# A change to a kernel

A Trainium2 kernel in raw Bass. Each change is traced through the code before it is run; then its result is given, and at the end why.

## The inputs

The reference program's inputs, by name, type and shape:

~~~text
L0_attn_x: float32 [8, 512, 256]
L0_attn_W_qkv: float32 [256, 768]
L0_attn_b_qkv: float32 [768]
L0_attn_W_proj: float32 [256, 256]
L0_attn_b_proj: float32 [256]
L0_ffn_gate_w: float32 [7, 256]
L0_ffn_expert_bias: float32 [7]
L0_ffn_sw1: float32 [256, 256]
L0_ffn_sb1: float32 [256]
L0_ffn_sw2: float32 [256, 256]
L0_ffn_sb2: float32 [256]
L0_ffn_rw1: float32 [7, 256, 256]
L0_ffn_rb1: float32 [7, 256]
L0_ffn_rw2: float32 [7, 256, 256]
L0_ffn_rb2: float32 [7, 256]
~~~

## The kernel

This version passes the check below. Parts that the changes do not touch are left out, as marked.

~~~python
from contextlib import ExitStack
import numpy as np
import concourse.bass as bass
from concourse import mybir
F32 = mybir.dt.float32
F32R = mybir.dt.float32r
U32 = mybir.dt.uint32
I32 = mybir.dt.int32
ALU = mybir.AluOpType
ACT = mybir.ActivationFunctionType
AX = mybir.AxisListType
P = 128
B, T, C = 8, 512, 256
HEADS = 16
DH = C // HEADS
TT = T // P
NT = B * TT
CH = C // P
TH = TT * HEADS
TC = TT * C
DIST = [0, 128, 256, 1, 2, 4, 8, 16, 32, 64]
ND = len(DIST)
WHOLE = 3
NSH = ND - WHOLE
COLUMN = [0, 8, 9, 1, 2, 3, 4, 5, 6, 7]
NEAR = 8
PIECES = {1: ((0, 112), (112, 15)), 2: ((0, 126),), 4: ((0, 112), (112, 12)), 8: ((0, 120),),
          16: ((0, 112),), 32: ((0, 96),), 64: ((0, 64),)}
E = 7
SHARED = E
EPS = 1e-5
SCALE = DH ** -0.5
TOK, WGT = C, C + 1
ROW = C + 2
RT = 70
SLOTS = RT * P
PACK = 7
XR = 8
KS = 4
VS = 4
GS = 2
BANKS = 5
YR = 4
PADS = 4
YLAG = 5
VLAG = 2
BIAS_ROWS = 2 * E + 4
assert RT >= 2 * NT + E - 1 and RT % PACK == 0
CONST = {}
_at = 0
for _name, _n in (("ident", P), ("mask", ND), ("before", P), ("ones", P),
                  ("edges", NT), ("tile_no", RT), ("nowhere", 1), ("rank0", E), ("expert", E),
                  ("token2", NT), ("row_expert", 1), ("row_hi", 1), ("row_lo", 1), ("octal", PACK),
                  ("minus_half", NT)):
    CONST[_name] = (_at, _n)
    _at += _n
NCONST = _at
def constants():
    c = np.zeros((P, NCONST), np.float32)
    p = np.arange(P)
    def put(name, v):
        at, n = CONST[name]
        c[:, at:at + n] = np.broadcast_to(np.asarray(v, np.float32), (P, n))
    put("ident", np.eye(P))
    far = np.zeros((P, ND))
    for i, d in enumerate(DIST):
        if d < P:
            far[:, COLUMN[i]] = np.where(p >= d, 0.0, -1e30)
    put("mask", far)
    put("before", p[:, None] < p[None, :])
    put("ones", np.ones((1, P)))
    put("edges", np.arange(NT)[None] * P)
    put("tile_no", np.arange(RT)[None])
    put("nowhere", np.full((1, 1), 2 * NT * P))
    put("rank0", (E - 1 - np.arange(E))[None])
    put("expert", np.arange(E)[None])
    put("token2", 2 * (np.arange(NT)[None] * P + p[:, None]))
    put("row_expert", np.where(p < 2 * E, p % E, np.where(p < 2 * E + 2, -1, np.where(p < BIAS_ROWS, -2, -3)))[:, None])
    put("row_hi", ((p < E) | (p == 2 * E) | (p == 2 * E + 2))[:, None])
    put("row_lo", (((p >= E) & (p < 2 * E)) | (p == 2 * E + 1) | (p == 2 * E + 3))[:, None])
    put("octal", 8.0 ** np.arange(PACK)[None])
    put("minus_half", np.full((1, NT), -0.5))
    return c
COST = dict(k=2, v=2, q=1, mix=0.5, proj=2, shup=1.7, shdn=2, tx=0.25, up=1, th=0.25, dn=1, yput=0, gsum=2.5)
def weave(main, fill, hold=0.0):
    total = sum(COST[s[0]] for s in fill) or 1
    out, done, n = [], 0.0, 0
    for i, s in enumerate(main):
        share = max(0.0, ((i + 1) / len(main) - hold) / (1 - hold))
        while n < len(fill) and done + COST[fill[n][0]] / 2 <= share * total:
            out.append(fill[n])
            done += COST[fill[n][0]]
            n += 1
        out.append(s)
    return out + fill[n:]
def tile_stages():
    out = []
    for i in range(RT + YLAG):
        if 0 <= i - YLAG < RT:
            out.append(("yput", i - YLAG))
        if 0 <= i - 3 < RT:
            out.append(("dn", i - 3))
        if 0 <= i - 2 < RT:
            out.append(("th", i - 2))
        if 0 <= i - 1 < RT:
            out.append(("up", i - 1))
        if i < RT:
            out.append(("tx", i))
    return out
TILES_AT = {2: 14, 3: 14, 4: 14, 5: 14, 6: 14}
INPUTS_AT = {3: 2, 4: 2, 5: 2, 6: 2}
SCATTERS_AT = {0: 22, 1: 42}
ENDS_AT = {7: 3, 8: 6}
def shared(b):
    return [("shup", b, 0), ("shup", b, 1), ("shdn", b, 0), ("shdn", b, 1)]
def combines():
    out = [("gload", b) for b in range(GS)]
    for b in range(B + 1):
        out += [("gsum", b, 0), ("gsum", b, 1)] if b < B else []
        out += [("comb", b - 1), ("store", b - 1)] if b else []
        out += [("gload", b - 1 + GS)] if b and b - 1 + GS < B else []
    return out
def attention(b):
    s = [("smul", b, 0)] if b < B else []
    for i in range(ND):
        if b < B:
            s += [("smul", b, i + 1)] if i + 1 < ND else []
            s += [("sred", b, i)]
            n = b * NSH + i - WHOLE + KS
            if i >= WHOLE and n < B * NSH:
                s += [("kshift", n // NSH, n % NSH + WHOLE)]
        if b == B or 0 < b and i < ND - 2:
            s += pv(b - 1, i)
    if b < B:
        s += [("sm1", b)]
    if 0 < b < B:
        s += pv(b - 1, ND - 2) + pv(b - 1, ND - 1)
    if b < B:
        s += [("sm2", b)]
    return s
def pv(b, i):
    n = b * NSH + i - WHOLE + VS - VLAG
    return [("pv", b, i)] + ([("vshift", n // NSH, n % NSH + WHOLE)] if i >= WHOLE and VS <= n < B * NSH else [])
def plan():
    s = []
    for b in range(B + 2):
        s += [("stat", b)] if b < B else []
        s += [("norm", b - 1), ("txn", b - 1, 0), ("txn", b - 1, 1)] if 0 <= b - 1 < B else []
        s += [("log", b - 2)] if 0 <= b - 2 < B else []
        s += [("tables",)] if b == B else []
    s += [("route",), ("k", 0, 0), ("k", 0, 1)] + [("q", 0, t) for t in range(TT)] + [("rcount", 0), ("rcount", 1)]
    s += [("kshift", 0, WHOLE + i) for i in range(KS)]
    s += shared(0)[:2] + [("rexp",)] + shared(0)[2:]
    s += [("v", 0, 0), ("v", 0, 1)] + shared(1) + [("vshift", 0, WHOLE + i) for i in range(VS)]
    tiles = tile_stages()
    ends = combines()
    inputs = list(range(B))
    scatters = [("scat", n) for n in range(2 * NT)]
    for b in range(B + 1):
        fill = []
        if b == 0:
            fill += [("k", 1, 0), ("k", 1, 1)] + shared(2) + shared(3) + shared(4)
        elif b < B:
            fill += [("v", b, 0), ("v", b, 1)]
        if b == 1:
            fill += shared(5) + shared(6) + shared(7)
        if 0 < b < B - 1:
            fill += [("k", b + 1, 0), ("k", b + 1, 1)]
        if b >= 2:
            fill += [("mix", b - 2, 0), ("mix", b - 2, 1), ("proj", b - 2, 0), ("proj", b - 2, 1)]
        n = TILES_AT.get(b, 0) * 5
        if b == B - 2:
            n = len(tiles)
        mine, tiles = tiles[:n], tiles[n:]
        if mine:
            step = max(1, len(mine) // (len(fill) + 1))
            merged = []
            for i, f in enumerate(fill):
                merged += mine[i * step:(i + 1) * step] + [f]
            fill = merged + mine[len(fill) * step:]
        main = attention(b)
        n = SCATTERS_AT.get(b, 0)
        if n:
            sc, scatters = scatters[:n], scatters[n:]
            per = -(-n // len(main))
            main = [x for i, st in enumerate(main) for x in [st] + sc[i * per:(i + 1) * per]] + sc[len(main) * per:]
        n = INPUTS_AT.get(b, 0)
        if n:
            main[len(main) // 2:len(main) // 2] = [("xload", inputs.pop(0)) for _ in range(n)]
        n = ENDS_AT.get(b, 0)
        if n:
            early = ends.index(("store", n - 1)) + 1
            early, ends = ends[:early], ends[early:]
            while ends and ends[0][0] == "gload":
                early.append(ends.pop(0))
            at = -(-len(main) // (len(early) + 1))
            main = [x for i in range(len(early) + 1) for x in main[i * at:(i + 1) * at] + early[i:i + 1]]
        w = weave(main, fill, 0.75 if b == 2 else 0.0)
        if b < B - 1:
            at = w.index(("sm1", b))
            w[at:at] = [("q", b + 1, t) for t in range(TT)]
        s += w
        if b == 1:
            s += scatters + [("tload", m) for m in range(XR)]
    s += [("mix", B - 1, 0), ("mix", B - 1, 1), ("proj", B - 1, 0), ("proj", B - 1, 1)]
    s += ends
    return s
PLAN = plan()
assert len(set(PLAN)) == len(PLAN)
def counted(kinds):
    return {s: n for n, s in enumerate(x for x in PLAN if x[0] in kinds)}
FILLS = counted(("txn", "rcount", "k", "v", "mix", "proj", "shup", "shdn", "tx", "up", "th", "dn", "gsum"))
DVE_ADDS = {0}
def build(nc, x, w_qkv, w_proj, bias_rows, gate_t, expert_bias, w1, w2, sb1, consts, out, slots_dram, routed_dram, shared_dram):
    x_b = x.rearrange("b (t p) c -> b p t c", p=P)
    out_b = out.rearrange("b (t p) c -> b p t c", p=P)
    shared_b = shared_dram.rearrange("(b t p) c -> b p t c", p=P, t=TT)
    routed_b = routed_dram.rearrange("(b t p k) c -> b p t (k c)", p=P, t=TT, k=2)
    slots_t = slots_dram.rearrange("(j p) c -> j p c", p=P)
    with ExitStack() as ctx:
        def sb(name, shape, dt=F32):
            return ctx.enter_context(nc.sbuf_tensor(name, shape, dt))
        def bank(name, n=1):
            return ctx.enter_context(nc.psum_tensor(name, [P, 512 * n], F32))
        def sem(name):
            return ctx.enter_context(nc.semaphore(name))
        def flat(t):
            names = " ".join("abcd"[:len(t.shape) - 1])
            return t.rearrange(f"p {names} -> p ({names})")
        rows = sb("rows", [P, NT, ROW])
        xnt = sb("xnt", [P, B, CH * T])
        w1_e, w2_e = sb("w1_e", [P, E + 1, CH, C]), sb("w2_e", [P, E + 1, CH, C])
        wqkv = sb("wqkv", [P, CH, 3 * C])
        wp = sb("wp", [P, CH, C])
        cst = sb("cst", [P, NCONST])
        bs1 = sb("bs1", [P, CH])
# ... lines 237 to 239 left out
        dense_pick, qkv_pick = sb("dense_pick", [P, P], F32R), sb("qkv_pick", [P, P], F32R)
        kbuf = [sb(f"k{i}", [P, TT + 1, C]) for i in range(2)]
        vbuf = [sb(f"v{i}", [P, TT + 1, C]) for i in range(2)]
        kslot = [sb(f"kslot{i}", [P, TC]) for i in range(KS)]
        vslots = sb("vslots", [P, VS, TC])
        prod = [sb("prod_a", [P, TC]), sb("prod_b", [P, (TT - 1) * C])]
        part = [None, sb("part_a", [P, (TT - 1) * C]), sb("part_b", [P, (TT - 2) * C])]
        acc = [sb(f"acc{i}", [P, TT, C]) for i in range(2)]
        sco = sb("sco", [P, TH, ND])
        ex = sb("ex", [P, TH, ND])
        prb_far = sb("prb_far", [P, TH, ND - NEAR])
        red = sb("red", [P, 3, TH])
        mixt = sb("mixt", [P, CH, T])
# ... lines 253 to 267 left out
        rows_f = rows[:].rearrange("p a b -> p (a b)")
        vs_f = vslots[:].rearrange("p a b -> p (a b)")
        rk = [vs_f[:, i * 256:(i + 1) * 256] for i in range(8)]
        je = vs_f[:, 2048:2048 + RT * E].rearrange("p (j e) -> p j e", e=E)
        bias_in = kslot[0][0:BIAS_ROWS, 0:3 * C]
        bias_tmp = kslot[1][0:BIAS_ROWS, 0:3 * C]
        w1_f, w2_f = flat(w1_e[:]), flat(w2_e[:])
        zpad = vs_f[:, 2600:2600 + PADS * ROW].rearrange("p (a n) -> p a n", a=PADS)
        def comb(b):
            n = b % GS
            return (w1_f[:, n * 2 * TC:(n + 1) * 2 * TC].rearrange("p (t k c) -> p t k c", t=TT, k=2),
                    w2_f[:, n * TC:(n + 1) * TC], w2_f[:, (GS + n) * TC:(GS + n + 1) * TC],
                    rows_f[:, b * TC:(b + 1) * TC])
        def k(name):
            at, n = CONST[name]
            return cst[:, at:at + n]
        ident = k("ident")
        q_ps = bank("q_ps", 2)
# ... lines 286 to 290 left out
        small_in, bias_got, wqkv_in, wp_in, ws_in, experts_in = map(
            sem, ("small_in", "bias_got", "wqkv_in", "wp_in", "ws_in", "experts_in"))
        zeroed, pad_made, tok_made, filled = map(sem, ("zeroed", "pad_made", "tok_made", "filled"))
        dve_done, bias_made = sem("dve_done"), sem("bias_made")
        stat_done, mv_done, eps_added, rstd_done, nb_done, norm_done = map(
            sem, ("stat_done", "mv_done", "eps_added", "rstd_done", "nb_done", "norm_done"))
        log_done, lg_done = sem("log_done"), sem("lg_done")
        rank_done, gap_done, exp_done, route_done = map(sem, ("rank_done", "gap_done", "exp_done", "route_done"))
        scat = [sem(f"scat{i}") for i in range(4)]
        w2_put = sem("w2_put")
        d_full = [sem(f"d_full{i}") for i in range(BANKS)]
        d_free = [sem(f"d_free{i}") for i in range(BANKS)]
        q_done = sem("q_done")
        k_in = [sem(f"k_in{i}") for i in range(KS)]
        v_in = [sem(f"v_in{i}") for i in range(VS)]
        smul_done, sred_done, masked, maxed, shifted, exped, summed, inverted, normed = map(
            sem, ("smul_done", "sred_done", "masked", "maxed", "shifted", "exped", "summed", "inverted", "normed"))
        pv_done, pv_added = sem("pv_done"), sem("pv_added")
        sh_out = [sem("sh_out0"), sem("sh_out1")]
        xs_in = [sem(f"xs_in{i}") for i in range(XR)]
        y_out = [sem(f"y_out{i}") for i in range(YR)]
        g_in = [sem(f"g_in{i}") for i in range(B)]
        xo_in = [sem(f"xo_in{i}") for i in range(B)]
        sg_done, o_made = sem("sg_done"), sem("o_made")
        o_out = [sem(f"o_out{i}") for i in range(GS)]
        def full(eng, stage):
            n = FILLS[stage]
            eng.wait_ge(d_full[n % BANKS], n // BANKS + 1)
            return bank_d[n % BANKS], d_free[n % BANKS]
        def drained(eng, *stages):
            for stage in stages:
                n = FILLS[stage]
                eng.wait_ge(d_free[n % BANKS], n // BANKS + 1)
        def y_landed(eng, m):
            for j in range(min(YR, m + 1)):
                eng.wait_ge(y_out[j], 16 * ((m - j) // YR + 1))
        def ring(i, b):
            return b * NSH + i - WHOLE
        def landed(fills, n, size):
            return 16 * sum(len(PIECES[DIST[WHOLE + j % NSH]]) + 1 for j in range(n % size, n + 1, size))
        def near(b, i):
            return i < WHOLE
        block = ctx.enter_context(nc.Block())
        @block.sync
        def _(sp):
            def load_x(b):
                sp.dma_start(rows[:, b * TT:(b + 1) * TT, 0:C], x_b[b]).then_inc(x_in[b], 16)
            load_x(0)
            sp.dma_start(cst[:], consts).then_inc(cst_in, 16)
            load_x(1)
            sp.dma_start(bs1[:], sb1).then_inc(small_in, 16)
            sp.dma_start(gate[:], gate_t.rearrange("(c p) e -> p c e", p=P)).then_inc(small_in, 16)
            sp.dma_start(ebias[:], expert_bias.rearrange("(a e) -> a e", a=1).to_broadcast([P, E])).then_inc(small_in, 16)
            sp.dma_start(bias_in, bias_rows).then_inc(bias_got, 16)
            for b in range(2, B):
                load_x(b)
            sp.dma_start(wqkv[:], w_qkv.rearrange("(c p) n -> p c n", p=P)).then_inc(wqkv_in, 16)
            for raw, dst in ((w1, w1_e), (w2, w2_e)):
                sp.dma_start(dst[:, SHARED], raw[SHARED].rearrange("(c p) n -> p c n", p=P)).then_inc(ws_in, 16)
            sp.dma_start(wp[:], w_proj.rearrange("(c p) n -> p c n", p=P)).then_inc(wp_in, 16)
            sp.wait_ge(pad_made, 2)
            whole = RT // PADS * PADS
            sp.dma_start(slots_dram[0:whole * P].rearrange("(j p a) c -> p j (a c)", p=P, a=PADS),
                         flat(zpad).rearrange("p (j n) -> p j n", j=1).to_broadcast([P, whole // PADS, PADS * ROW]))\
                .then_inc(filled, 16)
            sp.dma_start(slots_dram[whole * P:].rearrange("(p a) c -> p (a c)", a=PADS),
                         flat(zpad[0:(RT - whole) * P // PADS])).then_inc(filled, 16)
            for raw, dst in ((w1, w1_e), (w2, w2_e)):
                sp.dma_start(dst[:, 0:E], raw[0:E].rearrange("e (c p) n -> p e c n", p=P)).then_inc(experts_in, 16)
            def shift(dst, src, d, signal):
                for at, n in PIECES[d]:
                    sp.dma_start(dst[d + at:d + at + n, :], flat(src[at:at + n, 1:TT + 1, :])).then_inc(signal, 16)
                sp.dma_start(dst[0:d, :], flat(src[P - d:P, 0:TT, :])).then_inc(signal, 16)
            def load_tile(m):
                if m >= XR:
                    sp.wait_ge(y_out[(m - XR) % YR], 16 * ((m - XR) // YR + 1))
                sp.dma_start(xs[:, m % XR, :], slots_t[m]).then_inc(xs_in[m % XR], 16)
            for kind, *a in PLAN:
                if kind == "kshift":
                    b, i = a
                    n = ring(i, b)
                    drained(sp, ("k", b, 0), ("k", b, 1))
                    if b == 0:
                        sp.wait_ge(zeroed, 2)
                        sp.wait_ge(bias_made, 2)
                    if n >= KS:
                        m = n - KS
                        sp.wait_ge(sred_done, m // NSH * ND + m % NSH + WHOLE + 1)
                    shift(kslot[n % KS], kbuf[b % 2], DIST[i], k_in[n % KS])
                if kind == "vshift":
                    b, i = a
                    n = ring(i, b)
                    drained(sp, ("v", b, 0), ("v", b, 1))
                    if b == 0:
                        sp.wait_ge(zeroed, 2)
                        sp.wait_ge(route_done, 1)
                        sp.wait_ge(filled, 32)
                    if n >= VS:
                        m = n - VS
                        sp.wait_ge(pv_added, m // NSH * (ND - 1) + m % NSH + WHOLE)
                    shift(vslots[:, n % VS, :], vbuf[b % 2], DIST[i], v_in[n % VS])
                if kind == "shdn":
                    b, j = a
                    drained(sp, ("shdn", b, j))
                    sp.dma_start(shared_b[b, :, 2 * j:2 * j + 2, :], shb[j].rearrange("p (t c) -> p t c", c=C))\
                        .then_inc(sh_out[j], 16)
                if kind == "tload":
                    m = a[0]
                    if m == 0:
                        for j in range(4):
                            sp.wait_ge(scat[j], 16 * NT // 2)
                    load_tile(m)
                if kind == "xload":
                    sp.dma_start(comb(a[0])[3].rearrange("p (t c) -> p t c", c=C), x_b[a[0]]).then_inc(xo_in[a[0]], 16)
                if kind == "gload":
                    b = a[0]
                    if b == 0:
                        y_landed(sp, RT - 1)
                    if b >= GS:
                        drained(sp, ("gsum", b - GS, 0), ("gsum", b - GS, 1))
                    y, sh, g, xo = comb(b)
                    sp.dma_start(y.rearrange("p t k c -> p t (k c)"), routed_b[b]).then_inc(g_in[b], 16)
                    sp.dma_start(sh.rearrange("p (t c) -> p t c", c=C), shared_b[b]).then_inc(g_in[b], 16)
                if kind == "store":
                    b = a[0]
                    sp.wait_ge(o_made, b + 1)
                    sp.dma_start(out_b[b], comb(b)[2].rearrange("p (t c) -> p t c", c=C)).then_inc(o_out[b % GS], 16)
                if kind == "yput" and a[0] >= 2 and a[0] - 2 + XR < RT:
                    load_tile(a[0] - 2 + XR)
            for j in range(GS):
                sp.wait_ge(o_out[j], 16 * B // GS)
        @block.gpsimd
        def _(pool):
            pool.memset(zpad, 0.0).then_inc(pad_made, 1)
            pool.wait_ge(cst_in, 16)
            pool.wait_ge(pad_made, 1)
            pool.tensor_copy(zpad[:, :, TOK:TOK + 1].rearrange("p t a -> p (t a)").bitcast(U32),
                             k("nowhere").to_broadcast([P, PADS])).then_inc(pad_made, 1)
            for i in range(2):
                pool.memset(kbuf[i][:, 0, :], 0.0)
                pool.memset(vbuf[i][:, 0, :], 0.0).then_inc(zeroed, 1)
            pool.tensor_copy(rows[:, :, TOK:TOK + 1].rearrange("p t a -> p (t a)").bitcast(U32), k("token2"))\
                .then_inc(tok_made, 1)
            def scatter(n):
                j, t = divmod(n, NT)
                if n == 0:
                    pool.wait_ge(filled, 32)
                    pool.wait_ge(norm_done, NT)
                    pool.wait_ge(route_done, 1)
                    pool.wait_ge(tok_made, 1)
                if j == 1 and t % (NT // 2) == 0:
                    h = t // (NT // 2)
                    pool.wait_ge(scat[h], 16 * NT // 2)
                    pool.tensor_copy(rows[:, t:t + NT // 2, WGT:WGT + 1].rearrange("p t a -> p (t a)"),
                                     weight[:, 1, t:t + NT // 2]).then_inc(w2_put, 1)
                    pool.tensor_scalar(rows[:, t:t + NT // 2, TOK:TOK + 1].rearrange("p t a -> p (t a)").bitcast(U32),
                                       k("token2")[:, t:t + NT // 2], 1.0, None, ALU.add).then_inc(w2_put, 1)
                    pool.wait_ge(w2_put, 2 * h + 2)
                pool.indirect_dma_start(slots_dram, bass.IndirectOffsetOnAxis(ap=where[:, j, t:t + 1], axis=0),
                                        rows[:, t, :], None, bounds_check=SLOTS - 1, oob_is_err=False)\
                    .then_inc(scat[2 * j + t // (NT // 2)], 16)
            for kind, *a in PLAN:
                if kind == "norm":
                    b = a[0]
                    part_of = slice(b * TT, (b + 1) * TT)
                    pool.wait_ge(mv_done, (b + 1) * TT)
                    pool.tensor_scalar(rstd[:, 0, part_of], mv[:, part_of, 1], EPS, None, ALU.add).then_inc(eps_added, 1)
                    pool.wait_ge(eps_added, b + 1)
                    pool.tensor_tensor(rstd[:, 1, part_of], rstd[:, 0, part_of], k("minus_half")[:, part_of], ALU.pow)\
                        .then_inc(rstd_done, 1)
                if kind == "scat":
                    scatter(a[0])
                if kind == "pv" and a[1] and a[0] not in DVE_ADDS:
                    b, i = a
                    lo = DIST[i] if i < WHOLE else 0
                    pool.wait_ge(pv_done, b * ND + i + 1)
                    pool.wait_ge(pv_added, b * (ND - 1) + i - 1)
                    src = part[i] if i < WHOLE else vslots[:, ring(i, b) % VS, :]
                    dst = flat(acc[b % 2][:])[:, lo // P * C:]
                    pool.tensor_tensor(dst, dst, src[:], ALU.add).then_inc(pv_added, 1)
                if kind == "yput":
                    m = a[0]
                    drained(pool, ("dn", m))
                    pool.indirect_dma_start(
                        routed_dram, bass.IndirectOffsetOnAxis(ap=xs[:, m % XR, TOK:TOK + 1].bitcast(U32), axis=0),
                        ys[:, m % YR, :], None, bounds_check=2 * NT * P - 1, oob_is_err=False)\
                        .then_inc(y_out[m % YR], 16)
        @block.scalar
        def _(act):
            act.wait_ge(small_in, 48)
            for stage in PLAN:
                kind, *a = stage
                if kind == "norm":
                    b = a[0]
                    act.wait_ge(nb_done, b + 1)
                    for t in range(b * TT, (b + 1) * TT):
                        act.activation(rows[:, t, 0:C], rows[:, t, 0:C], ACT.Identity, bias=rstd[:, 2, t:t + 1],
                                       scale=rstd[:, 1, t:t + 1]).then_inc(norm_done, 1)
                if kind == "txn":
                    b, c = a
                    src, free = full(act, stage)
                    act.activation(xnt[:, b, c * T:(c + 1) * T], src[:], ACT.Copy).then_inc(free, 1)
                if kind == "rexp":
                    act.wait_ge(gap_done, 1)
                    act.activation(weight[:, 1, :], rk[7][:, 0:NT], ACT.Exp).then_inc(exp_done, 1)
                if kind == "k":
                    b, j = a
                    src, free = full(act, stage)
                    if b >= 2:
                        act.wait_ge(sred_done, ND * (b - 1))
                    act.activation(flat(kbuf[b % 2][:, 1 + 2 * j:3 + 2 * j, :]), src[:], ACT.Copy).then_inc(free, 1)
                if kind == "v":
                    b, j = a
                    src, free = full(act, stage)
                    if b >= 2:
                        act.wait_ge(pv_done, ND * (b - 1))
                    act.activation(flat(vbuf[b % 2][:, 1 + 2 * j:3 + 2 * j, :]), src[:], ACT.Copy).then_inc(free, 1)
                if kind == "shup":
                    b, i = a
                    src, free = full(act, stage)
                    act.activation(hs[:, i], src[:], ACT.Gelu, bias=bs1[:, i:i + 1]).then_inc(free, 1)
                if kind == "shdn":
                    b, j = a
                    src, free = full(act, stage)
                    if b:
                        act.wait_ge(sh_out[j], 16 * b)
                    act.activation(shb[j], src[:], ACT.Copy).then_inc(free, 1)
                if kind == "sm1":
                    b = a[0]
                    act.wait_ge(shifted, b + 1)
                    act.activation(ex[:], ex[:], ACT.Exp, scale=SCALE).then_inc(exped, 1)
                if kind == "mix":
                    b, c = a
                    src, free = full(act, stage)
                    act.activation(mixt[:, c], src[:], ACT.Copy).then_inc(free, 1)
                if kind == "proj":
                    b, j = a
                    src, free = full(act, stage)
                    act.activation(xnt[:, b, j * T:(j + 1) * T], src[:], ACT.Copy).then_inc(free, 1)
                if kind == "tx":
                    m = a[0]
# ... lines 532 to 543 left out
                if kind == "dn":
                    m = a[0]
                    src, free = full(act, stage)
                    if m >= YR:
                        act.wait_ge(y_out[m % YR], 16 * (m // YR))
                    elif m < 2:
                        act.wait_ge(sh_out[1], 16 * B)
                    act.activation(ys[:, m % YR], src[:, 0:C], ACT.Copy, scale=xs[:, m % XR, WGT:WGT + 1]).then_inc(free, 1)
                if kind == "gsum":
                    b, j = a
                    src, free = full(act, stage)
                    if b >= GS and j == 0:
                        act.wait_ge(o_out[b % GS], 16 * (b // GS))
                    act.activation(comb(b)[2][:, j * T:(j + 1) * T], src[:], ACT.Silu).then_inc(free, 1)
        @block.vector
        def _(dve):
            count = [0]
            def step(ins):
                count[0] += 1
                ins.then_inc(dve_done, 1)
                dve.wait_ge(dve_done, count[0])
            def bias_tables():
# ... lines 566 to 572 left out
                dve.scalar_tensor_tensor(hi, hi.bitcast(F32), k("row_hi")[0:BIAS_ROWS], bias_tmp, ALU.mult, ALU.add)\
                    .then_inc(bias_made, 1)
                step(dve.tensor_scalar(kslot[2][:, 0:P], k("ones"), k("row_expert"), None, ALU.mult))
                step(dve.tensor_scalar(dense_pick[:], kslot[2][:, 0:P], -1.0, None, ALU.is_equal))
                dve.tensor_scalar(qkv_pick[:], kslot[2][:, 0:P], -2.0, None, ALU.is_equal).then_inc(bias_made, 1)
                dve.memset(sco[:], -1e30)
            def route():
# ... lines 580 to 584 left out
                def te(a):
                    return a[:, 0:NT * E].rearrange("p (t e) -> p t e", e=E)
                def row_e(a):
                    return a.rearrange("p (a e) -> p a e", a=1).to_broadcast([P, NT, E])
                rank, win, sel1, sel2, slot, tmp, total = map(te, rk[0:7])
                small = rk[7]
# ... lines 591 to 600 left out
                step(dve.tensor_reduce(weight[:, 1, :], tmp, AX.X, ALU.add))
                step(dve.tensor_reduce(weight[:, 0, :], lg[:], AX.X, ALU.max))
                dve.tensor_tensor(small[:, 0:NT], weight[:, 1, :], weight[:, 0, :], ALU.subtract).then_inc(gap_done, 1)
                ones_sum, free = full(dve, ("rcount", 1))
# ... lines 605 to 631 left out
                step(dve.tensor_reduce(tile_ef[:], je, AX.X, ALU.add))
                step(dve.tensor_scalar(tile_ef[:], tile_ef[:], float(E - 1), None, ALU.min))
                packed = rk[0][0:1, 0:RT].rearrange("p (a n) -> p a n", n=PACK)
                step(dve.tensor_tensor(packed, tile_ef[0:1, :].rearrange("p (a n) -> p a n", n=PACK),
# ... lines 636 to 645 left out
            def over_heads(a):
                return a.rearrange("p (h a) -> p h a", a=1)
            def score_product(b, i):
                if i < WHOLE:
                    return prod[i % 2][:, 0:TC - DIST[i] // P * C]
                return kslot[ring(i, b) % KS][:]
            for kind, *a in PLAN:
                if kind == "stat":
# ... lines 654 to 670 left out
                if kind == "smul":
                    b, i = a
                    lo = DIST[i] // P * C if i < WHOLE else 0
                    if i == 0:
                        dve.wait_ge(q_done, TT * (b + 1))
                        drained(dve, ("k", b, 0), ("k", b, 1))
                    if i < WHOLE:
                        used = b * ND + i - 1 if i == 2 else (b - 1) * ND + WHOLE - i
                        if used > 0:
                            dve.wait_ge(sred_done, used)
                        src = flat(kbuf[b % 2][:])[:, C:C + TC - lo]
                    else:
                        n = ring(i, b)
                        dve.wait_ge(k_in[n % KS], landed(PIECES, n, KS))
                        src = kslot[n % KS][:]
                    dve.tensor_tensor(score_product(b, i), q_ps[:, lo:TC], src, ALU.mult).then_inc(smul_done, 1)
                if kind == "sred":
                    b, i = a
                    first = DIST[i] // P * HEADS if i < WHOLE else 0
                    dve.wait_ge(smul_done, b * ND + i + 1)
                    dve.tensor_reduce(sco[:, first:TH, COLUMN[i]],
                                      score_product(b, i).rearrange("p (h n) -> p h n", n=DH), AX.X, ALU.add)\
                        .then_inc(sred_done, 1)
                if kind == "sm1":
                    b = a[0]
                    dve.wait_ge(sred_done, ND * (b + 1))
                    dve.tensor_tensor(sco[:, 0:HEADS, :], sco[:, 0:HEADS, :],
                                      k("mask").rearrange("p (a d) -> p a d", a=1).to_broadcast([P, HEADS, ND]), ALU.add)\
                        .then_inc(masked, 1)
                    dve.wait_ge(masked, b + 1)
                    dve.tensor_reduce(red[:, 0], sco[:], AX.X, ALU.max).then_inc(maxed, 1)
                    dve.wait_ge(maxed, b + 1)
                    dve.tensor_tensor(ex[:], sco[:], over_heads(red[:, 0]).to_broadcast([P, TH, ND]), ALU.subtract)\
                        .then_inc(shifted, 1)
                if kind == "sm2":
# ... lines 706 to 713 left out
                    if b:
                        dve.wait_ge(pv_added, (b - 1) * (ND - 1) + 2)
                    dve.tensor_tensor(prb_far[:], ex[:, :, NEAR:ND], inv.to_broadcast([P, TH, ND - NEAR]), ALU.mult)\
                        .then_inc(normed, 1)
                if kind == "pv":
                    b, i = a
                    first = DIST[i] // P * HEADS if i < WHOLE else 0
                    if i == 0:
                        dve.wait_ge(normed, 2 * b + 2)
                        drained(dve, ("v", b, 0), ("v", b, 1))
                    p = prb[:, :, COLUMN[i]] if COLUMN[i] < NEAR else prb_far[:, first:TH, COLUMN[i] - NEAR]
                    p = p.rearrange("p (h a) -> p h a", a=1).to_broadcast([P, TH - first, DH])
                    if i < WHOLE:
                        src = flat(vbuf[b % 2][:])[:, C:C + (TH - first) * DH]
                        if i == 0:
                            if b >= 2:
                                drained(dve, ("mix", b - 2, 0), ("mix", b - 2, 1))
                            dst = flat(acc[b % 2][:])
                        else:
                            if b:
                                dve.wait_ge(pv_added, (b - 1) * (ND - 1) + i)
                            dst = part[i][:]
                    else:
                        n = ring(i, b)
                        dve.wait_ge(v_in[n % VS], landed(PIECES, n, VS))
                        src = dst = vslots[:, n % VS, :]
                    dve.tensor_tensor(dst.rearrange("p (h n) -> p h n", n=DH), src.rearrange("p (h n) -> p h n", n=DH),
                                      p, ALU.mult).then_inc(pv_done, 1)
                    if b in DVE_ADDS and i:
                        lo = DIST[i] if i < WHOLE else 0
                        dve.wait_ge(pv_done, b * ND + i + 1)
                        dve.wait_ge(pv_added, b * (ND - 1) + i - 1)
                        to = flat(acc[b % 2][:])[:, lo // P * C:]
                        dve.tensor_tensor(to, to, dst, ALU.add).then_inc(pv_added, 1)
                if kind == "comb":
                    b = a[0]
                    y, sh, g, xo = comb(b)
                    drained(dve, ("gsum", b, 0), ("gsum", b, 1), ("proj", b, 0), ("proj", b, 1))
                    dve.wait_ge(xo_in[b], 16)
                    dve.tensor_tensor(g, g, xnt[:, b, :], ALU.mult).then_inc(sg_done, 1)
# ... lines 754 to 756 left out
        def _(pe):
            pe.wait_ge(cst_in, 16)
            def take(stage):
                n = FILLS[stage]
                if n >= BANKS:
                    pe.wait_ge(d_free[n % BANKS], n // BANKS)
                return bank_d[n % BANKS], d_full[n % BANKS]
            def tokens(o, left, right, pick, bias):
                pe.matmul(o, pick, bias, start=True, stop=False)
                for c in range(CH):
                    mm = pe.matmul(o, left(c), right(c), start=False, stop=c == CH - 1)
                return mm
            experts = {}
            for stage in PLAN:
# ... lines 771 to 778 left out
                if kind == "log":
                    b = a[0]
                    if b == 0:
                        pe.wait_ge(small_in, 48)
                    drained(pe, ("txn", b, 0), ("txn", b, 1))
                    for t in range(TT):
                        for c in range(CH):
# ... lines 786 to 794 left out
                if kind in ("k", "v"):
                    b, j = a
                    at = C if kind == "k" else 2 * C
                    dst, fullsem = take(stage)
                    if stage == ("k", 0, 0):
                        pe.wait_ge(wqkv_in, 16)
                        pe.wait_ge(bias_made, 2)
                    for n in range(2):
                        t = 2 * j + n
                        mm = tokens(dst[:, n * C:(n + 1) * C], lambda c: xnt[:, b, c * T + t * P:c * T + (t + 1) * P],
                                    lambda c: wqkv[:, c, at:at + C], qkv_pick[:], brow[:, at:at + C])
                    mm.then_inc(fullsem, 1)
                if kind == "q":
                    b, t = a
                    if b:
                        pe.wait_ge(smul_done, b * ND)
                    else:
                        pe.wait_ge(lg_done, 1)
                    tokens(q_ps[:, t * C:(t + 1) * C], lambda c: xnt[:, b, c * T + t * P:c * T + (t + 1) * P],
# ... lines 814 to 823 left out
                if kind == "shdn":
                    b, j = a
                    dst, fullsem = take(stage)
                    drained(pe, ("shup", b, 0), ("shup", b, 1))
                    for n in range(2):
                        t = 2 * j + n
# ... lines 830 to 832 left out
                if kind == "mix":
                    b, c = a
                    dst, fullsem = take(stage)
                    pe.wait_ge(pv_added, (ND - 1) * (b + 1))
                    for t in range(TT):
                        mm = pe.transpose(dst[:, t * P:(t + 1) * P], acc[b % 2][:, t, c * P:(c + 1) * P], ident)
                    mm.then_inc(fullsem, 1)
                if kind == "proj":
# ... lines 841 to 843 left out
                    dst, fullsem = take(stage)
                    drained(pe, ("mix", b, 0), ("mix", b, 1))
                    for n in range(2):
                        t = 2 * j + n
# ... lines 848 to 872 left out
                if kind == "th":
                    m = a[0]
                    drained(pe, ("up", m))
                    dst, fullsem = take(stage)
                    for c in range(CH):
                        mm = pe.transpose(dst[:, c * P:(c + 1) * P], hr[:, m % 2, c * P:(c + 1) * P], ident)
                    mm.then_inc(fullsem, 1)
                if kind == "up":
                    m = a[0]
                    drained(pe, ("tx", m))
                    dst, fullsem = take(stage)
                    tokens(dst[:, 0:C], lambda c: xs_t[:, m % 2, c * P:(c + 1) * P],
                           lambda c: w1_e[:, bass.ds(experts[m], 1), c, :].rearrange("p a n -> p (a n)"),
                           tile_row[:, m:m + 1].to_broadcast([P, P]), brow[:, 0:C]).then_inc(fullsem, 1)
                if kind == "dn":
                    m = a[0]
                    drained(pe, ("th", m))
                    dst, fullsem = take(stage)
                    tokens(dst[:, 0:C], lambda c: hr_t[:, m % 2, c * P:(c + 1) * P],
                           lambda c: w2_e[:, bass.ds(experts[m], 1), c, :].rearrange("p a n -> p (a n)"),
                           tile_row[:, m:m + 1].to_broadcast([P, P]), brow[:, C:2 * C]).then_inc(fullsem, 1)
def kernel(L0_attn_x, L0_attn_W_qkv, L0_attn_b_qkv, L0_attn_W_proj, L0_attn_b_proj, L0_ffn_gate_w,
# ... lines 895 to 912 left out
    for name, v in a.items():
        arrays[f"in_{name}"] = np.ascontiguousarray(v)
        args[name] = nc.dram_tensor(f"in_{name}", v.shape, F32, kind="ExternalInput").ap()
    args["out"] = nc.dram_tensor("out_x", (B, T, C), F32, kind="ExternalOutput").ap()
    args["slots_dram"] = nc.dram_tensor("slots", (SLOTS, ROW), F32, kind="Internal").ap()
    args["routed_dram"] = nc.dram_tensor("routed", (2 * NT * P, C), F32, kind="Internal").ap()
    args["shared_dram"] = nc.dram_tensor("shared", (NT * P, C), F32, kind="Internal").ap()
    build(nc, **args)
    r = run_bass_kernel_spmd(nc, [arrays], core_ids=[0])
    return r.results[0]["out_x"]
~~~

## The check

Each version is built for the chip and then run in the instruction-level simulator with its race detector on. The run must end, and the outputs must be finite and agree with the reference within bounds. A version can fail by a data race, a semaphore race, a deadlock, NaN or inf, wrong values, a read of memory that it has not written, or a refusal by the build. The simulator fills memory that was never written with NaN and refuses most reads of bytes that still belong to an earlier tile.

## Change 1, to the kernel above

~~~diff
--- before.py
+++ after.py
@@ -328,8 +328,10 @@
             return b * NSH + i - WHOLE
         def landed(fills, n, size):
             return 16 * sum(len(PIECES[DIST[WHOLE + j % NSH]]) + 1 for j in range(n % size, n + 1, size))
-        def near(b, i):
-            return i < WHOLE
+        def shift(eng, dst, src, d, signal):
+            for at, n in PIECES[d]:
+                eng.dma_start(dst[d + at:d + at + n, :], flat(src[at:at + n, 1:TT + 1, :])).then_inc(signal, 16)
+            eng.dma_start(dst[0:d, :], flat(src[P - d:P, 0:TT, :])).then_inc(signal, 16)
         block = ctx.enter_context(nc.Block())
         @block.sync
         def _(sp):
@@ -357,26 +359,11 @@
                          flat(zpad[0:(RT - whole) * P // PADS])).then_inc(filled, 16)
             for raw, dst in ((w1, w1_e), (w2, w2_e)):
                 sp.dma_start(dst[:, 0:E], raw[0:E].rearrange("e (c p) n -> p e c n", p=P)).then_inc(experts_in, 16)
-            def shift(dst, src, d, signal):
-                for at, n in PIECES[d]:
-                    sp.dma_start(dst[d + at:d + at + n, :], flat(src[at:at + n, 1:TT + 1, :])).then_inc(signal, 16)
-                sp.dma_start(dst[0:d, :], flat(src[P - d:P, 0:TT, :])).then_inc(signal, 16)
             def load_tile(m):
                 if m >= XR:
                     sp.wait_ge(y_out[(m - XR) % YR], 16 * ((m - XR) // YR + 1))
                 sp.dma_start(xs[:, m % XR, :], slots_t[m]).then_inc(xs_in[m % XR], 16)
             for kind, *a in PLAN:
-                if kind == "kshift":
-                    b, i = a
-                    n = ring(i, b)
-                    drained(sp, ("k", b, 0), ("k", b, 1))
-                    if b == 0:
-                        sp.wait_ge(zeroed, 2)
-                        sp.wait_ge(bias_made, 2)
-                    if n >= KS:
-                        m = n - KS
-                        sp.wait_ge(sred_done, m // NSH * ND + m % NSH + WHOLE + 1)
-                    shift(kslot[n % KS], kbuf[b % 2], DIST[i], k_in[n % KS])
                 if kind == "vshift":
                     b, i = a
                     n = ring(i, b)
@@ -388,7 +375,7 @@
                     if n >= VS:
                         m = n - VS
                         sp.wait_ge(pv_added, m // NSH * (ND - 1) + m % NSH + WHOLE)
-                    shift(vslots[:, n % VS, :], vbuf[b % 2], DIST[i], v_in[n % VS])
+                    shift(sp, vslots[:, n % VS, :], vbuf[b % 2], DIST[i], v_in[n % VS])
                 if kind == "shdn":
                     b, j = a
                     drained(sp, ("shdn", b, j))
@@ -490,6 +477,17 @@
                     b, c = a
                     src, free = full(act, stage)
                     act.activation(xnt[:, b, c * T:(c + 1) * T], src[:], ACT.Copy).then_inc(free, 1)
+                if kind == "kshift":
+                    b, i = a
+                    n = ring(i, b)
+                    drained(act, ("k", b, 0), ("k", b, 1))
+                    if b == 0:
+                        act.wait_ge(zeroed, 2)
+                        act.wait_ge(bias_made, 2)
+                    if n >= KS:
+                        m = n - KS
+                        act.wait_ge(sred_done, m // NSH * ND + m % NSH + WHOLE + 1)
+                    shift(act, kslot[n % KS], kbuf[b % 2], DIST[i], k_in[n % KS])
                 if kind == "rexp":
                     act.wait_ge(gap_done, 1)
                     act.activation(weight[:, 1, :], rk[7][:, 0:NT], ACT.Exp).then_inc(exp_done, 1)
~~~

### Trace

**Step 1. The diff, hunk by hunk.**
- Hunk 1: `near(b, i)` goes and `shift(eng, dst, src, d, signal)` is defined at build scope. It issues the piece DMAs and the wrap DMA on `eng`.
- Hunk 2: the SP-local `shift` goes. So does SP's `kshift` branch, with its waits on `d_free` (through `drained`), `zeroed`, `bias_made` and `sred_done`. It touches `kslot`, `kbuf` and `k_in`.
- Hunk 3: SP's `vshift` calls `shift(sp, ...)`. It touches `vslots`, `vbuf` and `v_in`.
- Hunk 4: the scalar block gains the `kshift` branch with the same four kinds of wait, on `act`, placed at the plan position of `kshift`.

**Step 2. Names and legality.** Is `near` still needed? No printed line calls it; the left-out parts cannot be checked. `shift` is closed over by both blocks, and its body matches the old one with `sp` replaced by `eng`. A DMA issued from ACT is HWDGE in the Trainium skill's DMA page, the same as from SP. These are plain fp32 SBUF-to-SBUF copies with no cast or transpose, so the operands are legal. For d = 1 the pieces cover rows 1 to 112, 113 to 127, and the wrap row 0, each starting at dim 0. Nothing changes in shape.

**Step 3. The `vshift` hunk.** It is still issued by SP with `drained(sp, ("v", b, 0), ("v", b, 1))`, the `b == 0` waits and `pv_added`. Did it lean on the removed `kshift` waits? Its source `vbuf` pad row is covered by its own `zeroed` wait, and the `vslots` scratch by `route_done` and `filled`. Its own printed waits protect both buffers.

**Step 4. Other SP operations after the removed waits.** `tload` 0 waits on all four `scat` semaphores. `xload` comes later on SP (b ≥ 3) and so follows those waits. `gload` has `y_landed` and, from b = 2, `drained`; `store` has `o_made`. None touches `kslot` or `kbuf`.

**Step 5. First trips on ACT.** The plan has `("k", 0, 0), ("k", 0, 1)`, then the `q` and `rcount` stages, then `kshift(0, 3)` to `kshift(0, 6)`. ACT has already issued both k copies, and `drained(act, ...)` waits for their completion increments, so the DMA read of `kbuf[0]` follows the write. `zeroed` reaches 2 from Pool, early in its stream. `bias_made` reaches 2 in `bias_tables`; that function is partly left out, but its two increments are printed. The `tables` stage precedes `route`. Does DVE need a later ACT step before `bias_made`? `rexp` is consumed after `gap_done`, inside `route`, hence later. These four trips pass on what is printed.

**Step 6. The slot-reuse wait.** For n ≥ 4, m = n − 4. In `attention(b)` the stage with n = 7b + i − 3 + 4 follows `("sred", b, i)`. Its target is `m // 7 * 10 + m % 7 + 3 + 1`, which is 10b + i + 1, that very `sred`. For b = 0, i = 3, n = 4, the target is 4. DVE reaches it from `smul(0,3)` and its `k_in` wait for n = 0, already issued. This wait does not look forward in the plan.

**Step 7. The `drained` wait.** SP could wait here for a copy that ACT made later in the plan, since SP was a different sequencer. ACT now waits for its own copy. So is `("k", b, *)` always ahead of the first `("kshift", b, 3)` in PLAN? That first `kshift` arises in batch b − 1 at i = 6: n = 7(b−1) + 6 − 3 + 4 = 7b.

**Step 8. Batch 0, `kshift(1, 3)`.** Main holds 10 `smul`, 10 `sred`, 7 `kshift`, `sm1`, `sm2`, so 29, plus 22 scatters gives 51. Fill cost is 4 + 3 × 7.4 = 26.2, with k first. `k(1,0)` enters when share × 26.2 ≥ 1, before item 2; `k(1,1)` when it is ≥ 3, before item 6. `kshift(1,3)` comes after `sred(0,6)`, far beyond both. This batch is safe on ACT.

**Step 9. Batch 1, `kshift(2, 3)`.** The fill order here is `v(1,0), v(1,1)`, then `shared(5) + shared(6) + shared(7)`, and only then `k(2,0), k(2,1)`. The costs are 4 + 22.2 + 4 = 30.2. `k(2,0)` enters when 26.2 + 1 ≤ share × 30.2, a share of at least 0.9007.

Main items of `attention(1)`, counted: `smul(1,0)` is 1. Trips i = 0, 1, 2 add 3 each, giving 10. i = 3 adds `smul, sred, kshift(1,7), pv(0,3)`, giving 14. i = 4 gives 18. i = 5 adds a `vshift` too, giving 23. i = 6 puts `smul(1,7)` at 24, `sred(1,6)` at 25 and `kshift(2,3)` at 26, since n = 7 + 3 + 4 = 14. i = 6 ends at 28, i = 7 at 33, i = 8 at 36, i = 9 at 38. `sm1` is 39, `pv(0,8)` and `pv(0,9)` each with a `vshift` end at 43, and `sm2` is 44.

The 42 scatters have `per` = ceil(42 / 44) = 1, one behind each of the first 42 items, for a length of 86. `kshift(2,3)` is item 2 × 26 − 1 = 51, share 0.593. `k(2,0)` enters before item 78 (77/86 = 0.895 is too small, 78/86 = 0.907 suffices), and `k(2,1)` needs 29.2 / 30.2 = 0.967, so item 84. The hold of 0.75 applies only to b = 2, and the `q(2, t)` stages inserted before `sm1(1)` do not reorder these.

Thus PLAN has `kshift(2,3)` before both k copies of batch 2.

**Step 10. Can another increment release it?** ACT stands at `drained(act, ("k", 2, 0), ("k", 2, 1))`, which waits for `d_free[n % 5] >= n // 5 + 1`. The drain of `k(2,0)` is the `activation(...).then_inc(free, 1)` in ACT's own `k` branch, later in the same stream. Could a later fill on that bank supply the count? PE's `take` for it waits `d_free >= n' // 5`, which already includes the missing drain. The earlier `rcount` drains belong to their own fills. So the count stays one short at best. ACT's control stream is in order, and the wait cannot be overtaken.

**Step 11. What stops around it.** ACT never issues `sm1(1)`, at item 77, so `exped` stays at 1. DVE cannot complete the softmax of batch 1, and the later `shup` and `shdn` drains also halt, so PE blocks on bank reuse. No progress path remains.

**Step 12. Races before that point.** `kslot` reuse is covered by `sred_done`. `kbuf` pads are covered by `zeroed`, bias scratch by `bias_made`, and each load by the full `k_in` count in `landed`. An ACT overwrite of `kbuf[b % 2]` waits `sred_done >= ND * (b - 1)`, which implies that the earlier shifts landed. None of these opens a race before the stall.

**Step 13. Weighing.** The only fault found is the self-wait on ACT at `kshift(2,3)`. It follows from the fixed plan order and does not depend on timing. The forecast is that the run will stall in batch 1 and be reported as a deadlock.

Verdict before the run: it deadlocks (chance of passing: 3 in 100).

### Result

The version deadlocked.

~~~text
DeadlockException: Deadlock detected!
simulate(): machine quiescent with 9 timeline(s) still parked — deadlock:
  Core 0: ACT waits for an instruction of its own.
  Core 0: ACT is stuck at I-1578 (EventSemaphore, just before kernel.py:333): d_free3 (Sem146) is 11 and must be >= 12. ACT I-1612 (Activation, kernel.py:499) would add 1, but comes 23 instructions after this wait, on the same engine; 70 more instructions would add to it.
  Core 0: PL is stuck at I-861 (EventSemaphore, just before kernel.py:457): pv_done (Sem166) is 10 and must be >= 12. DVE I-3039 (TensorTensor, kernel.py:738) would add 1, but comes 10 instructions after I-3020, where DVE is stuck; 69 more instructions would add to it.
  Core 0: SP is stuck at I-157 (DMACopy, kernel.py:382): d_free1 (Sem144) is 11 and must be >= 12. ACT I-1593 (Activation, kernel.py:515) would add 1, but comes 10 instructions after I-1578, where ACT is stuck; 70 more instructions would add to it.
  Core 0: DVE is stuck at I-3020 (TensorReduce, kernel.py:706): exped (Sem162) is 1 and must be >= 2. ACT I-1609 (Activation, kernel.py:519) would add 1, but comes 21 instructions after I-1578, where ACT is stuck; 6 more instructions would add to it.
  Core 0: PE is stuck at I-4048 (EventSemaphore, just before kernel.py:763): d_free4 (Sem147) is 10 and must be >= 11. ACT I-1583 (Activation, kernel.py:509) would add 1,
~~~

## Trying a fix

Step 9 names the fault and step 10 the missing drain: ACT waits for d_free3 >= 12 at 11, and its own I-1612 is 23 instructions ahead. The repair must place every early kshift(b, i) behind k(b, 1), in all batches, including batch 2 with its 0.75 hold.

~~~diff
--- before.py
+++ after.py
@@ -205,4 +205,9 @@
     s += [("mix", B - 1, 0), ("mix", B - 1, 1), ("proj", B - 1, 0), ("proj", B - 1, 1)]
     s += ends
+    for b in range(1, B):
+        early = [x for x in s[:s.index(("k", b, 1))] if x[:2] == ("kshift", b)]
+        s = [x for x in s if x not in early]
+        at = s.index(("k", b, 1)) + 1
+        s[at:at] = early
     return s
 PLAN = plan()
~~~

Each shift now follows both ACT copies it waits for, while fill numbers and the order of shifts stay the same. Moved shifts wait only for sred stages of the preceding batch, earlier in PLAN, and their products come in the next batch. The remaining risk is a second wait cycle, because ACT now halts for DVE, or a left-out line that relied on SP's former waits. The printed waits show neither, so a pass is likely. Chance of passing: 88 in 100.

The patched version passed the check.

The run confirms that the patched order ends without a deadlock or a reported race; the patched version was not run on a chip. The patch cures the fault and keeps the shifts on ACT. It gives up some lead of the moved shifts over the products that read them. Another place to mend is `fill`, with `k` put first, but the 0.75 hold of batch 2 would then have to change too. No run tested the batches separately.

## Why change 1 failed

The rule, from the code and the message: an in-order stream cannot pass a wait that only its own later instruction satisfies. In the kernel before the change SP issued these shifts, so ACT could go on to the copy that SP awaited. ScalarE's queue is strict FIFO by the Trainium skill, so a chip would hang too (not run).

The trace in hindsight. The forecast was right. Steps 9 and 10 decided it, and the message bears both out; recounting Steps 6, 8 and 9 gives the same numbers. Step 11's `exped` at 1 also appears in the message. Step 11 was wrong on one point: PE does not block on bank reuse but on the `drained` wait of `("shdn", 7, 0)` for the drain of `("shup", 7, 0)`, which is fill 54, on bank 4 with target 11. The verdict does not depend on it. Step 5 rested partly on the left-out `bias_tables`; the run got past that wait, so that doubt is settled. Step 2's `near` in left-out lines caused no build error, and the patched version, which also lacks it, passed.

To carry over. When a wait-and-DMA branch moves to the engine that produces what it waits for, check in the real plan order that every awaited producer stage precedes it on that engine, including batches whose fill order differs from the first.
